# A change to a kernel

A Trainium2 kernel in raw Bass. Each change is traced through the code before it is run; then its result is given, and at the end why.

## The inputs

The reference program's inputs, by name, type and shape:

~~~text
L0_attn_video: float32 [8, 512, 128]
L0_attn_Wq: float32 [128, 128]
L0_attn_bq: float32 [128]
L0_attn_Wk: float32 [128, 128]
L0_attn_bk: float32 [128]
L0_attn_Wv: float32 [128, 128]
L0_attn_bv: float32 [128]
L0_attn_Wo: float32 [128, 128]
L0_attn_bo: float32 [128]
L0_attn_proj: float32 [32, 8]
L0_attn_W1: float32 [512, 128]
L0_attn_b1: float32 [512]
L0_attn_W2: float32 [128, 512]
L0_attn_b2: float32 [128]
L0_attn_g2: float32 [128]
L0_attn_be2: float32 [128]
L0_attn_g3: float32 [128]
L0_attn_be3: float32 [128]
L0_ffn_gate_W: float32 [8, 128]
L0_ffn_gate_b: float32 [8]
L0_ffn_wi_W: float32 [512, 128]
L0_ffn_wi_b: float32 [512]
L0_ffn_wo_W: float32 [128, 512]
L0_ffn_wo_b: float32 [128]
L0_ffn_lora_A: float32 [8, 4, 128]
L0_ffn_lora_B: float32 [8, 512, 4]
L0_c: float32 [8, 128]
L0_wmod: float32 [128, 768]
L1_attn_wq: float32 [128, 1024]
L1_attn_wk: float32 [128, 1024]
L1_attn_wv: float32 [128, 1024]
L1_attn_wo: float32 [1024, 128]
L1_attn_W1: float32 [16, 64, 64]
L1_attn_b1: float32 [16, 1, 64]
L1_attn_theta: float32 [16, 64, 1]
L1_attn_theta_bias: float32 [16, 1, 1]
L1_attn_alpha: float32 [64]
L1_attn_gamma: float32 [16, 1, 64]
L1_attn_beta: float32 [16, 1, 64]
L1_ffn_W_r: float32 [128, 128]
L1_ffn_W_k: float32 [128, 128]
L1_ffn_W_v: float32 [128, 128]
L1_ffn_mu_r: float32 [128]
L1_ffn_mu_k: float32 [128]
L1_c: float32 [8, 128]
L1_wmod: float32 [128, 768]
~~~

## The kernel

This version passes the check below. Parts that the changes do not touch are left out, as marked.

~~~python
from contextlib import ExitStack
import numpy as np
import concourse.bass as bass
from concourse import mybir
F32 = mybir.dt.float32
BF16 = mybir.dt.bfloat16
ALU = mybir.AluOpType
ACT = mybir.ActivationFunctionType
AX = mybir.AxisListType.X
B, N, D = 8, 512, 128
PAIRS = B // 2
T = N // 128
# ... lines 13 to 19 left out
H, HD, K = 16, 64, 64
NJ = N // K
HW = H * HD
HP = H // 2
HH = H // 2
# ... lines 25 to 30 stand in the diff
    where, at = {}, 0
    for name, width in spec:
        where[name] = (at, width)
        at += width
    return where, at
PACKS = {
# ... lines 37 to 44 left out
    "rows": [("bv", D), ("bo", D), ("b2", D), ("g3", D), ("be3", D), ("wo_b", D), ("gate_b", E), ("theta_bias", H)],
# ... lines 46 to 61 left out
(MIX_STATS, MIX_NORM, MIX_SHIFT, MIX_IN, MIX_OUT, N_MIX) = range(6)
SLOTS = 2 * NJ
ORDERS = {
# ... lines 65 to 71 left out
    "ACT": ("001110110010110011100111011000010111100100010010r1k0slka0vlsqqa0v1dkklae1vwdleavk11wq00ldkfefalvdqqewawkv0olff111dokqe"
            "avdlewkaw11qvq100dklfeav00dkl0ewafwvldoqf111kaqevl1000dkfw1aevdol0qwk0amfv0kfld0eqqoav0ewm1qkfdl001wae01vdlqfwaedqwvfo"
            "011e1fwdoews0ff1mm1srok10lkmmav0lqma0k1vldk1laevqdeka11vwwd00lqqafekdwvlfqaeqkvw1of0ldf11kaelqwvdmm11ae1kvq00ldkoawvf0"
            "0lde111wkfeav0qdlq1owafevkqwldf1e000kwadv0lof0kavl0eqfd0kq0eawolvqwd100kfemml1a0wvdqf1eaovm11fwqd01fdewews0s1ffo1mmr1k"
            "k0llaova01mmqvk0qld1ekamlvdewka11vq00ldkqlfawevdqfeakwwv1fol0qd11keaqlvfmmwdok11aev1l00dqkwavef00d0l111wfekavwdqoklfqa"
# ... lines 77 to 88 stand in the diff
BANKS = ("0123456710235467315607312546073461072534610725436071254360721543607215436027154360271543675467674567565764576746754654"
         "5674565764756475647564754675475675745745456456746546576576576576475746756475645746746547674654756746547564756745674567"
         "4565746654765747564574567546546547647547456476457645764567456456475465476456464567456576457657547654764576576547654765"
         "4754764565456745657645747546745745745745764764756745674567465767654764567467456456456456764567567567457465475675475764"
         "5764574574567456465745657465746576476564764674675475475474567454657645645475647565467467465746574654764576476545765467"
# ... lines 94 to 100 left out
}
def turns(engine):
    taken = dict.fromkeys(PER_TOKEN, 0)
    for what in ORDERS[engine]:
        pair, step = divmod(taken[what], PER_TOKEN[what])
# ... lines 106 to 117 stand in the diff
        def sb(name, shape, dtype=F32):
            return ctx.enter_context(nc.sbuf_tensor(name, shape, dtype))
        def new_sem(name):
            return ctx.enter_context(nc.semaphore(name))
        ps = ctx.enter_context(nc.psum_tensor("ps", [128, 8, 512], F32))
# ... lines 123 to 127 left out
        cT = tile["cols"][:, 0:2 * B].rearrange("p (l b) -> p l b", l=2)
# ... lines 129 to 144 left out
        w_theta = sb("w_theta", [128, H])
# ... lines 146 to 149 left out
        w_first = sb("w_first", [C, 2, HH, HD])
# ... lines 151 to 154 left out
        gg3 = sb("gg3", [128, 2, 2, D])
        x = sb("x", [128, 2, T, D])
        L = []
        for u in range(2):
            tiles = sb(f"tiles{u}", [128, 6, N])
# ... lines 160 to 166 stand in the diff
                big=rows_, ek=sb(f"ek{u}", [128, T, G, 129]), kmax=sb(f"kmax{u}", [128, T, H0]),
                kmx=sb(f"kmx{u}", [128, H0]), stab=sb(f"stab{u}", [H0, 1]), sd=sb(f"sd{u}", [H0, H0]),
                ctx=sb(f"ctx{u}", [128, 2, G, 32]), y=sb(f"y{u}", [128, T, D]),
                lg=sb(f"lg{u}", [128, T, E]), lm=sb(f"lm{u}", [128, T]), eq=sb(f"eq{u}", [128, T, E]),
                um=sb(f"um{u}", [128, T, 2 * E * R]), umT=sb(f"umT{u}", [128, N]),
            ))
            L[u]["rden"] = L[u]["qmax"]
            L[u]["numT"] = tiles[:, 0, :]
        xc_pair = sb("xc", [128, 2, NJ, D])
        h3_pair = sb("h3", [128, 2, NJ, 2, K])
        w_sb_t = sb("w_sb", [128, 2, 2, HH, HD])
        w_sb = w_sb_t[0:C]
        kT1_t = sb("keys1", [128, H, 2 * K])
        kT1 = kT1_t[0:C]
        qT1_t = sb("queries1", [128, H, 2 * K])
        qT1 = qT1_t[0:C]
        k_tok = sb("k_tok", [128, HW])
# ... lines 184 to 200 stand in the diff
        h4_flat, diff_flat = (t[:, :, :, :].rearrange("p j b t -> p (j b t)") for t in (h4, diff))
        kact = hat6[:, :, :].rearrange("p j d -> p (j d)")
        r_sb = h4_flat
        compose = w_sb_t[:, :, :, :, :].rearrange("p f b h d -> p (f b h d)")
# ... lines 205 to 210 left out
        s_w0 = k_sc[0:C, :, 0:HD]
        gam_bet = zq_sqq[0:2 * 32 + 1, 0:HW]
        s_part = zq_sqq[0:2 * 32 + 1, HW:HW + HW // 2].bitcast(BF16)
        s_sum = h3_pair[0:C, 0, :, :, :].rearrange("p j b t -> p (j b t)")[:, 0:HW // 2].rearrange("p (h d) -> p h d", h=H)
        s_wmod = zq_sqq[:, 0:12 * D]
        s_mask = xc_pair[:, 0, 0:FEAT // D, :].rearrange("p j d -> p (j d)")
        s_sig = mix_r[:, 0:2 * B].rearrange("p (l b) -> p l b", l=2)
        s_gate = mix_r[:, 64:64 + 8 * B].rearrange("p (n k b) -> p n k b", n=2, k=4)
        s_mean = mix_k[0:C, 0:H]
        names = [f"{n}_{u}" for n in PER_BATCH for u in range(2)] + PER_PAIR
        names += [f"filled_{i}" for i in range(8)] + [f"drained_{i}" for i in range(8)]
        S = {n: new_sem(n) for n in names}
        x_loaded = [new_sem(f"x_loaded_{u}") for u in range(2)]
        out_stored = new_sem("out_stored")
        pool_set, dve_set, act_set, pe_set = (new_sem(n) for n in ("pool_set", "dve_set", "act_set", "pe_set"))
        set_step = new_sem("set_step")
        loads = {
# ... lines 228 to 231 left out
            "ttt": [(tile["ttt"][:, :], a["ttt"]), (s_wv, a["wv1"]), (s_gam_bet, a["gam_bet_rows"].partition_broadcast(128)),
                    (s_the, a["theta"].partition_broadcast(128)), (s_w0, a["w0"].rearrange("c (h d) -> c h d", h=H))],
# ... lines 234 to 239 left out
        LEVELS = HD.bit_length() - 1
# ... lines 241 to 251 left out
        def _(pe):
# ... lines 253 to 267 left out
            def ready(name):
                b, n = fills[name]
                pe.wait_ge(S[f"drained_{b}"], n)
            loaded(pe, "mod")
            pe.wait_ge(dve_set, 1)
            for n in range(12):
                last = mm(bank[7][:, n * B:(n + 1) * B], s_wmod[:, n * D:(n + 1) * D], s_sig[:, n // 6, :], start=True, stop=True)
# ... lines 275 to 277 left out
            def transposed_hat(name, p, u, sem):
                b = begin(f"{name}{u}_{p}")
                for t in range(T):
                    pe.wait_ge(S[f"{sem}_{u}"], T * p + t + 1)
                    last = nc.tensor.transpose(bank[b][:, t * 128:(t + 1) * 128], L[u]["hat"][:, t, :], ident[:, :])
                end(last, b)
            def layer0(p, step, u):
                l = L[u]
# ... lines 286 to 443 left out
            def predict(b, src, f):
                for h in range(HH * f, HH * (f + 1)):
                    for c in range(2):
                        last = mm(bank[b][64 * c:64 * c + 64, (h % HH) * HD:(h % HH + 1) * HD],
# ... lines 448 to 454 left out
            def start_state(f):
# ... lines 456 to 460 left out
                last.then_inc(S["w_started"], 1)
            def start(p):
                for u in range(2):
                    ready(f"h3T{u}_{p}")
                b = begin(f"rate_{p}")
                for j in range(NJ):
                    last = mm(bank[b][:, j * H:(j + 1) * H], chunk(p, j), w_theta[:, :], start=True, stop=True)
# ... lines 468 to 477 left out
            def slot(what, p, s):
                p, s, j, f, g, hs, cols = slot_of(p, s)
# ... lines 480 to 484 left out
                elif what == "a":
                    b = begin(f"z_{g}")
                    pe.wait_ge(S["w_ready"], (SLOTS + 2) * p + s + 1)
# ... lines 488 to 493 left out
                elif what == "d":
                    pe.wait_ge(S["k_scaled"], g + 1)
                    pe.wait_ge(S["grad_ready"], g + 1)
                    for h in range(HH):
                        for c in range(2):
                            last = mm(bank[2 * f + c][0:C, h * HD:(h + 1) * HD], k_sc[64 * c:64 * c + 64, HH * f + h, :],
                                      grad[64 * c:64 * c + 64, h, :], start=False, stop=(h == HH - 1), skip_group_check=True)
                    last.then_inc(S["dw_done"], 1)
# ... lines 502 to 506 left out
                elif what == "e":
                    b = begin(f"zq_{g}")
                    pe.wait_ge(S["w_ready"], (SLOTS + 2) * p + s + 3)
                    ready(f"qT_{g}")
                    predict(b, qT1, f)
                elif what == "f":
                    turned(f"zT_{g}", zq_hat[:, cols], lambda: pe.wait_ge(S["zq_ready"], g + 1))
# ... lines 514 to 523 left out
            def mixing(p, step):
# ... lines 525 to 528 left out
                elif step == MIX_NORM:
                    b = begin(f"h4_{n}")
                    pe.wait_ge(S["ln6_hat"], n + 1)
# ... lines 532 to 534 left out
                elif step == MIX_IN:
                    pe.wait_ge(S["mix_ready"], 2 * n + 2)
                    b = begin(f"key_{n}")
                    end(mm(bank[b], w_kf[:, :], mix_k[:, :], start=True, stop=True), b)
                    b = begin(f"r_{n}")
# ... lines 540 to 542 left out
                elif step == MIX_OUT:
                    b = begin(f"val_{n}")
                    pe.wait_ge(S["key_ready"], n + 1)
# ... lines 546 to 571 left out
            return bank[b]
        def drained(name):
            return S[f"drained_{fills[name][0]}"]
        def ready(eng, name):
            b, n = fills[name]
# ... lines 577 to 590 stand in the diff
            def modulated(name, dst, shift, scl_):
                src = filled(act, name)
                nc.scalar.activation(dst, src, ACT.Identity, bias=shift, scale=scl_)\
                   .then_inc(drained(name), 1)
            def layer0(p, step, u):
                l, c = L[u], 2 * p + u
# ... lines 597 to 599 left out
                elif step == QKV:
                    for name, dst, dst2, bias in (("qT", "qT", "q2", b_q0), ("kT", "kT", "k2", b_k0)):
                        src = filled(act, f"{name}{u}_{p}")
                        nc.scalar.activation(l[dst][:, :], src, ACT.Identity, bias=bias[:, :])
                        nc.scalar.activation(l[dst2][:, :], src, ACT.Square, bias=bias[:, :]).then_inc(drained(f"{name}{u}_{p}"), 1)
                    src = filled(act, f"gates{u}_{p}")
                    nc.scalar.copy(g_ab0[:, u, :, :].rearrange("p k d -> p (k d)"), src[:, 0:2 * D]).then_inc(drained(f"gates{u}_{p}"), 1)
                elif step == K_MAX:
                    for n in range(2):
                        for r in range(2):
                            src = filled(act, f"xk{u}{n}{r}_{p}").rearrange("p (t g f) -> p t g f", t=2, g=2)
                            nc.scalar.copy(l["ek"][:, 2 * n:2 * n + 2, 2 * r:2 * r + 2, 0:128], src).then_inc(drained(f"xk{u}{n}{r}_{p}"), 1)
                elif step == STABLE:
                    for t in range(T):
                        for r in range(2):
                            ready(act, f"xq{u}{t // 2}{r}_{p}")
                        nc.scalar.activation(l["big"][:, t, :], l["big"][:, t, :], ACT.Exp).then_inc(S[f"q_exp_{u}"], 1)
                elif step == Q_FEATURES:
                    ready(act, f"kb{u}_{p}")
                    for g in range(G):
                        src = filled(act, f"fq{u}{g}_{p}")
                        nc.scalar.activation(l["qf"][:, g, :], src, ACT.Identity, bias=EPS_K).then_inc(drained(f"fq{u}{g}_{p}"), 1)
                    src = filled(act, f"ctxT{u}_{p}")
                    nc.scalar.copy(l["ctx"][:, :, :, :].rearrange("p n g d -> p (n g d)"), src[:, 0:256]).then_inc(drained(f"ctxT{u}_{p}"), 1)
                elif step == K_FEATURES:
                    for t in range(T):
# ... lines 626 to 629 left out
                        nc.scalar.activation(l["ek"][:, t, :, 0:128], l["ek"][:, t, :, 0:128], ACT.Exp).then_inc(S[f"k_exp_{u}"], 1)
                elif step == ATTEND:
                    src = filled(act, f"den{u}_{p}")
                    nc.scalar.copy(l["y"][:, :, :].rearrange("p t d -> p (t d)"), src).then_inc(drained(f"den{u}_{p}"), 1)
                    filled(act, f"num{u}_{p}")
                    nc.scalar.copy(l["numT"], bank[fills[f"num{u}_{p}"][0]]).then_inc(drained(f"num{u}_{p}"), 1)
                elif step == LN2:
                    modulated(f"x1T{u}_{p}", l["kT"][:, :], be2[:, :], g2[:, :])
                elif step in (FF1, EXPERT1):
                    name, bias = ("f1", b_1) if step == FF1 else ("f2", b_i)
                    for f in range(NF):
                        src = filled(act, f"{name}{u}{f}_{p}")
                        nc.scalar.activation(l["big"][:, f, :], src, ACT.Relu, bias=bias[:, f:f + 1]).then_inc(drained(f"{name}{u}{f}_{p}"), 1)
                elif step == LN4:
                    modulated(f"h2T{u}_{p}", l["hT"][:, :], mod_all[:, 3, c:c + 1], mod_all[:, 4, c:c + 1])
                elif step == LORA:
                    src = filled(act, f"umT{u}_{p}")
                    nc.scalar.copy(l["umT"][0:2 * E * R, :], src[0:2 * E * R, :]).then_inc(drained(f"umT{u}_{p}"), 1)
                elif step == LN5:
# ... lines 649 to 651 left out
                        filled(act, f"o{NJ - 1}_{p - 2}")
                    src = filled(act, f"h3T{u}_{p}")
                    nc.scalar.activation(h3_pair[:, p % 2, :, u, :], src.rearrange("p (j t) -> p j t", j=NJ), ACT.Identity,
                                         bias=mod_all[:, 6, c:c + 1], scale=mod_all[:, 7, c:c + 1]).then_inc(drained(f"h3T{u}_{p}"), 1)
# ... lines 656 to 662 stand in the diff
                nc.scalar.copy(w_sb[:, f, :, :, :].rearrange("p b h d -> p b (h d)"), first).then_inc(S["w_ready"], 1)
            def state(f):
                nc.scalar.copy(w_sb[:, f, :, :, :].rearrange("p b h d -> p (b h d)"),
                               ps[0:C, 2 * f:2 * f + 2, :].rearrange("p a c -> p (a c)")).then_inc(S["w_ready"], 1)
            def split_heads(key, dst, f):
                src = filled(act, key).rearrange("p (g t) -> p g t", g=4)
                d = dst[0:HD, HH * f:HH * (f + 1), :].rearrange("p (g e) t -> p g e t", e=2)
                nc.scalar.copy(d[:, :, 0, :], src[0:HD])
# ... lines 671 to 677 stand in the diff
                nc.scalar.copy(g_att[:, p % 2, :], src[:, 0:D]).then_inc(drained(f"g_att_{p}"), 1)
                if p == 0:
                    src = filled(act, "compose")
                    nc.scalar.copy(w_qo[:, :], src[:, 0:D])
                    nc.scalar.copy(bc_out1[:, :], src[:, D:2 * D]).then_inc(drained("compose"), 1)
            def slot(what, p, s):
                p, s, j, f, g, hs, cols = slot_of(p, s)
                if what == "k":
                    src = filled(act, f"k1_{g}")
                    if g >= 2:
                        act.wait_ge(S["k_scaled"], g - 1)
                    nc.scalar.copy(k_tok[:, cols], src).then_inc(drained(f"k1_{g}"), 1)
                elif what == "l":
                    split_heads(f"kT_{g}", kT1, f)
                elif what == "a":
                    src = filled(act, f"z_{g}")
                    if g:
                        act.wait_ge(S["z_var"], g)
# ... lines 696 to 702 stand in the diff
                elif what == "q":
                    split_heads(f"qT_{g}", qT1, f)
                elif what == "e":
                    src = filled(act, f"zq_{g}")
                    if g:
                        act.wait_ge(S["zq_var"], g)
                    nc.scalar.activation(sqq, src, ACT.Square).then_inc(S["zq_squared"], 1)
# ... lines 710 to 716 stand in the diff
            def attended(p, j):
                src = filled(act, f"o{j}_{p}")
                if NJ * p + j >= 2:
                    act.wait_ge(S["x_ttt"], NJ * p + j - 1)
                nc.scalar.copy(att1[:, j % 2, :], src[:, 0:D]).then_inc(drained(f"o{j}_{p}"), 1)
            def mixing(p, step):
                half, step = divmod(step, N_MIX)
# ... lines 724 to 730 stand in the diff
                elif step == MIX_NORM:
                    src = filled(act, f"h4_{n}").rearrange("p (j b t) -> p j b t", j=4, b=2)
                    nc.scalar.activation(h4[:, :, 0, :], src[:, :, 0, :], ACT.Identity,
                                         bias=mod_all[:, 9, 2 * p:2 * p + 1], scale=mod_all[:, 10, 2 * p:2 * p + 1])
                    nc.scalar.activation(h4[:, :, 1, :], src[:, :, 1, :], ACT.Identity,
                                         bias=mod_all[:, 9, 2 * p + 1:2 * p + 2], scale=mod_all[:, 10, 2 * p + 1:2 * p + 2]).then_inc(drained(f"h4_{n}"), 1)
                elif step == MIX_IN:
                    src = filled(act, f"key_{n}")
                    nc.scalar.activation(kact, src, ACT.Relu).then_inc(drained(f"key_{n}"), 1)
# ... lines 740 to 746 stand in the diff
                elif what == "r":
                    start(p)
                elif what == "s":
                    if p == 0:
                        act.wait_ge(S["w_started"], step + 1)
                        state(step)
                    else:
                        act.wait_ge(S["dw_done"], SLOTS * p - 1 + step)
# ... lines 755 to 763 left out
        def _(dve):
            V = nc.vector
            steps = [0]
            def counted(ins, sem):
                steps[0] += 1
                ins.then_inc(sem, 1)
                return steps[0]
            set_steps = [0]
            def link0(ins):
                set_steps[0] += 1
                ins.then_inc(set_step, 1)
                dve.wait_ge(set_step, set_steps[0])
            def go_on(ins):
                return counted(ins, S["dve_step"])
            def settled(n):
                dve.wait_ge(S["dve_step"], n)
            def link(ins):
                settled(go_on(ins))
            def over(ap, n):
                return ap.unsqueeze(1).broadcast_to([128, n, D])
            def norm_stats(name, u, src):
                l = L[u]
                for t in range(T):
                    n = go_on(V.bn_stats(l["stats"][:, t, :], src[:, t, :]))
                settled(n)
                for t in range(T):
                    last = V.bn_aggr(l["mv"][:, t, :], l["stats"][:, t, :])
# ... lines 791 to 798 stand in the diff
            def add_row(name, p, u, row):
                src = filled(dve, f"{name}{u}_{p}").rearrange("p (t d) -> p t d", t=T)
                V.tensor_tensor(L[u]["y"][:, :, :], src, over(row[:, :], T), ALU.add).then_inc(drained(f"{name}{u}_{p}"), 1)
# ... lines 802 to 807 stand in the diff
                norm_stats("ln1", u, x[:, u, :, :])
            link0(V.tensor_tensor(rate[:, :], token_rate, alpha, ALU.add))
            link0(V.tensor_scalar(rate[:, :], rate[:, :], 0.0, -ROOT_HD / HD, ALU.max, ALU.mult))
            V.tensor_scalar(mu_r, mu_r, -1.0, None, ALU.add)
            V.tensor_scalar(mu_k, mu_k, -1.0, None, ALU.add)
# ... lines 813 to 815 left out
            link0(V.tensor_copy(mod_all[:, :, :].rearrange("p k b -> p (k b)"), bank[7][:, 0:12 * B]))
            of3 = mod_all[:, :, :].rearrange("p (g three) b -> p g three b", three=3)
            V.tensor_scalar(of3[:, :, 1, :], of3[:, :, 1, :], 1.0, None, ALU.add)
            gv, sign, size = of3[:, :, 2, :], s_gate[:, 0, :, :], s_gate[:, 1, :, :]
            V.tensor_scalar(sign, gv, 0.0, 2.0, ALU.is_ge, ALU.mult)
            link0(V.tensor_scalar(size, gv, -1.0, None, ALU.mult))
            link0(V.tensor_tensor(size, size, gv, ALU.max))
            link0(V.tensor_scalar(size, size, 0.25, None, ALU.max))
            last = V.scalar_tensor_tensor(gv, sign, -1.0, size, ALU.add, ALU.mult)
# ... lines 825 to 831 left out
            def layer0(p, step, u):
                l = L[u]
# ... lines 834 to 841 left out
                elif step == QKV:
                    src = filled(dve, f"v{u}_{p}").rearrange("p (t d) -> p t d", t=T)
                    V.tensor_tensor(l["v"][:, :, :], src, over(bc_v0[:, :], T), ALU.add).then_inc(drained(f"v{u}_{p}"), 1)
                    ready(dve, f"gates{u}_{p}")
                    V.tensor_tensor(gg3[:, u, 0, :], g_ab0[:, u, 0, :], bc_g3[:, :], ALU.mult)
                    link(V.tensor_tensor(gg3[:, u, 1, :], g_ab0[:, u, 0, :], bc_be3[:, :], ALU.mult))
                    go_on(V.tensor_tensor(g_ab0[:, u, 0, :], g_ab0[:, u, 1, :], bc_wo[:, :], ALU.mult))
                elif step == Q_SHIFT:
                    src = filled(dve, f"dq{u}_{p}")
                    V.tensor_copy(l["qd"][:, :, :].rearrange("p t h -> p (t h)"), src[:, 0:T * H0]).then_inc(drained(f"dq{u}_{p}"), 1)
                    for n in range(2):
                        for r in range(2):
                            ts, hr = slice(2 * n, 2 * n + 2), slice(8 * r, 8 * r + 8)
                            src = filled(dve, f"xq{u}{n}{r}_{p}").rearrange("p (t h m) -> p t h m", t=2, h=H0 // 2)
                            link(V.tensor_reduce(l["qmax"][:, ts, hr], src, AX, ALU.max))
                            if n == 0 and r == 0:
                                ready(dve, f"dq{u}_{p}")
                            link(V.tensor_tensor(l["qmax"][:, ts, hr], l["qmax"][:, ts, hr], l["qd"][:, ts, hr], ALU.add))
                            V.tensor_tensor(l["big"][:, ts, 256 * r:256 * (r + 1)].rearrange("p t (h m) -> p t h m", m=M), src,
                                            l["qmax"][:, ts, hr].unsqueeze(3).broadcast_to([128, 2, H0 // 2, M]), ALU.subtract)\
                             .then_inc(drained(f"xq{u}{n}{r}_{p}"), 1)
                elif step == K_MAX:
                    for t in range(T):
                        for r in range(2):
                            ready(dve, f"xk{u}{t // 2}{r}_{p}")
                        n = go_on(V.tensor_reduce(l["kmax"][:, t, :].rearrange("p (g h) -> p g h", g=G), l["ek"][:, t, :, 0:128].rearrange("p g (h m) -> p g h m", m=M), AX, ALU.max))
                    settled(n)
                    V.tensor_reduce(l["kmx"][:, :], l["kmax"][:, :, :].rearrange("p t h -> p h t"), AX, ALU.max).then_inc(S[f"k_max_ready_{u}"], 1)
                elif step == STABLE:
                    src = filled(dve, f"kmT{u}_{p}")
                    V.tensor_reduce(l["stab"][:, :], src[0:H0, 0:128], AX, ALU.max).then_inc(drained(f"kmT{u}_{p}"), 1)
                    ready(dve, f"kmT{u}_{p}")
                    V.tensor_scalar(l["sd"][:, :], ident[0:H0, 0:H0], l["stab"][:, :], None, ALU.mult).then_inc(S[f"k_stab_ready_{u}"], 1)
                elif step == K_SHIFT:
                    shift = filled(dve, f"kb{u}_{p}")[:, 0:T * H0].rearrange("p (t g h) -> p t g h", t=T, g=G)
                    for t in range(T):
                        e = l["ek"][:, t, :, 0:128].rearrange("p g (h m) -> p g h m", m=M)
                        off = shift[:, t].unsqueeze(3).broadcast_to([128, G, H0 // G, M])
                        if t < T - 1:
                            V.tensor_tensor(e, e, off, ALU.subtract).then_inc(S[f"k_shifted_{u}"], 1)
                        else:
                            V.tensor_tensor(e, e, off, ALU.subtract).then_inc(drained(f"kb{u}_{p}"), 1)
                elif step == CONTEXT:
                    loaded(dve, "attn2")
                    src = filled(dve, f"ctx{u}_{p}")
                    V.scalar_tensor_tensor(l["y"][:, 0, :], src[:, 0:128], src[:, 128:129], ctx_mask, ALU.add, ALU.mult)
                    V.scalar_tensor_tensor(l["y"][:, 1, :], src[:, 256:384], src[:, 384:385], ctx_mask, ALU.add, ALU.mult).then_inc(drained(f"ctx{u}_{p}"), 1)
                elif step == ATTN_T:
                    src = filled(dve, f"denT{u}_{p}").rearrange("p (t h e) -> p t h e", t=T, e=DH)
                    link(V.reciprocal(l["rden"][:, :, :], src[:, :, :, 0]))
                    V.tensor_copy(l["qT"][:, :].rearrange("p (c e) -> p c e", e=DH),
                                  l["rden"][:, :, :].rearrange("p t h -> p (t h)").unsqueeze(2).broadcast_to([128, T * H0, DH])).then_inc(drained(f"denT{u}_{p}"), 1)
                elif step == ATTN_N:
                    src = filled(dve, f"rden{u}_{p}")
                    ready(dve, f"num{u}_{p}")
                    V.tensor_tensor(l["q2"][:, :], l["numT"], src, ALU.mult).then_inc(drained(f"rden{u}_{p}"), 1)
                    biased[u] = go_on(V.tensor_tensor(x[:, u, :, :], x[:, u, :, :], over(gg3[:, u, 1, :], T), ALU.add))
# ... lines 899 to 902 left out
                    norm_apply("ln2", p, u, l["y"])
                elif step == FF2:
                    add_row("y2", p, u, bc_b2)
                    norm_stats("ln3", u, l["y"])
                elif step == LN3:
# ... lines 908 to 915 stand in the diff
                    settled(n)
                    norm_stats("ln4", u, x[:, u, :, :])
                elif step == LN4:
                    norm_apply("ln4", p, u, x[:, u, :, :])
                elif step == GATE:
# ... lines 921 to 923 left out
                    link(V.tensor_tensor(lg, src[:, :, 0:E], bc_gate[:, :].unsqueeze(1).broadcast_to([128, T, E]), ALU.add))
                    link(V.tensor_reduce(lm[:, :], lg, AX, ALU.max))
                    link(V.tensor_tensor(eq, lg, lm[:, :].unsqueeze(2).broadcast_to([128, T, E]), ALU.is_ge))
                    link(V.tensor_tensor(eq, eq, first[:, :].unsqueeze(1).broadcast_to([128, T, E]), ALU.mult))
                    link(V.tensor_reduce(lm[:, :], eq, AX, ALU.max))
                    link(V.tensor_tensor(eq, eq, lm[:, :].unsqueeze(2).broadcast_to([128, T, E]), ALU.is_equal))
# ... lines 930 to 934 left out
                    last.then_inc(drained(f"gate{u}_{p}"), 1)
                elif step == EXPERT1:
                    dve.wait_ge(S[f"ln4_hat_{u}"], T * (p + 1))
                    biased[u] = go_on(V.tensor_tensor(x[:, u, :, :], x[:, u, :, :], over(g_ab0[:, u, 0, :], T), ALU.add))
                elif step == EXPERT2:
                    src = filled(dve, f"y3{u}_{p}").rearrange("p (t d) -> p t d", t=T)
                    V.tensor_tensor(l["y"][:, :, :], src, over(g_ab0[:, u, 1, :], T), ALU.mult).then_inc(drained(f"y3{u}_{p}"), 1)
                    ready(dve, f"y3{u}_{p}")
                    settled(biased[u])
                    V.tensor_tensor(x[:, u, :, :], x[:, u, :, :], l["y"][:, :, :], ALU.add).then_inc(S[f"x_layer0_{u}"], 1)
# ... lines 945 to 950 left out
            def per_head(ap):
                return ap.unsqueeze(2).broadcast_to([ap.shape[0], HH, HD])
            half_way = [0, 0]
            def slot(what, p, s):
                p, s, j, f, g, hs, cols = slot_of(p, s)
                if what == "a":
# ... lines 957 to 964 stand in the diff
                    dve.wait_ge(S["g_hat"], g + 1)
                    V.tensor_tensor(gbase[:, cols], gbase[:, cols], filled(dve, f"t1_{g}"), ALU.add).then_inc(drained(f"t1_{g}"), 1)
                    ready(dve, f"t1_{g}")
                    ready(dve, f"z_{g}")
                    half_way[0] = go_on(V.tensor_tensor(tmp[:, :], gbase[:, cols], zhat[:, cols], ALU.mult))
                    half_way[1] = go_on(V.tensor_reduce(c12[:, f, 0, :], heads(gbase[:, cols]), AX, ALU.add))
                elif what == "c":
                    settled(half_way[0])
                    link(V.tensor_reduce(c12[:, f, 1, :], heads(tmp[:, :]), AX, ALU.add))
                    link(V.tensor_tensor(heads(tmp[:, :]), heads(zhat[:, cols]), per_head(c12[:, f, 1, :]), ALU.mult))
                    V.tensor_tensor(gbase[:, cols], gbase[:, cols], tmp[:, :], ALU.subtract).then_inc(S["grad_base"], 1)
                    settled(half_way[1])
                    dve.wait_ge(S["grad_base"], g + 1)
                    if g:
                        dve.wait_ge(S["dw_done"], g)
                    V.scalar_tensor_tensor(grad[:, :, :], per_head(c12[:, f, 0, :]), -1.0 / HD, heads(gbase[:, cols]), ALU.mult, ALU.add).then_inc(S["grad_ready"], 1)
# ... lines 981 to 995 stand in the diff
                n = 2 * p + half
                xh = xc_pair[:, p % 2, 4 * half:4 * half + 4, :]
                if step == MIX_STATS:
                    dve.wait_ge(S["x_ttt"], NJ * p + 4 * half + 4)
                    for j in range(4):
                        k = go_on(V.bn_stats(stats6[:, j, :], xh[:, j, :]))
                    settled(k)
                    for j in range(4):
# ... lines 1004 to 1011 stand in the diff
                elif step == MIX_SHIFT:
                    ready(dve, f"h4_{n}")
                    V.tensor_tensor(diff[:, :, :, 1:K], h4[:, :, :, 1:K], h4[:, :, :, 0:K - 1], ALU.subtract)
                    V.tensor_tensor(diff[:, 1:4, :, 0], h4[:, 1:4, :, 0], h4[:, 0:3, :, K - 1], ALU.subtract)
                    if half == 0:
                        V.tensor_copy(diff[:, 0, :, 0], h4[:, 0, :, 0])
                        link(V.tensor_copy(h4_last[:, :], h4[:, 3, :, K - 1]))
                    else:
# ... lines 1020 to 1028 stand in the diff
                    o3 = diff_flat.rearrange("p (j d) -> p j d", j=4)
                    link(V.tensor_tensor(o3, o3, over(g_mix[:, :], 4), ALU.mult))
                    V.tensor_tensor(xh, xh, o3, ALU.add).then_inc(S["x_final"], 1)
            for what, p, step in turns("DVE"):
                if what in "01":
                    layer0(p, step, int(what))
                elif what == "r":
# ... lines 1036 to 1042 stand in the diff
            def load(name):
                for dst, src in loads[name]:
                    sp.dma_start(dst, src).then_inc(loaded_sem[name], 16)
            def load_x(p):
                for u in range(2):
# ... lines 1048 to 1050 left out
            def move_x(p):
                if p >= 2:
                    sp.wait_ge(out_stored, 64 * (p - 1))
                for b in range(2):
                    sp.wait_ge(S[f"x_layer0_{b}"], p + 1)
                    for odd in range(2):
                        sp.dma_start(xc_pair[64 * b:64 * b + 64, p % 2, :, :].rearrange("p (t o) d -> p t o d", o=2)[:, :, odd, :],
                                     x[64 * odd:64 * odd + 64, b, :, :]).then_inc(S["x_moved"], 16)
                sp.wait_ge(S["x_moved"], 64 * (p + 1))
            def store(p, half):
                sp.wait_ge(S["x_final"], 2 * p + half + 1)
# ... lines 1062 to 1080 left out
        def _(pool):
# ... lines 1082 to 1087 left out
            for t, value in ((ones[:, :], 1.0), (L[0]["ek"][:, :, :, 128:129], EPS_K), (L[1]["ek"][:, :, :, 128:129], EPS_K)):
# ... lines 1089 to 1099 left out
            then_all(tt(w_t1[:, n], w_k1[:, n], s_wv[:, n], ALU.subtract) for n in quarters)
# ... lines 1101 to 1107 left out
            for n in range(3):
                row = slice(32 * n, 32 * n + 1)
                if n < 2:
                    then_all(P.tensor_copy(s_part[:, n4], gam_bet[:, n4]) for n4 in quarters)
                    then(P.tensor_copy(target_bias[row, :], s_part[row]))
                    then_all(tt(gam_bet[:, n4], gam_bet[:, n4], s_part[:, n4], ALU.subtract) for n4 in quarters)
# ... lines 1114 to 1116 left out
            th = s_the.rearrange("p (h d) -> p h d", h=H)
            w = HD // 2
            while w > 1:
                then(tt(th[:, :, 0:w], th[:, :, 0:w], th[:, :, w:2 * w], ALU.add))
                w //= 2
            then(tt(w_theta[:, 0:H].unsqueeze(2), th[:, :, 0:1], th[:, :, 1:2], ALU.add))
            w = HD // 2
            then(tt(s_sum, s_w0[:, :, 0:w], s_w0[:, :, w:2 * w], ALU.add))
            while w > 2:
                w //= 2
                then(tt(s_sum[:, :, 0:w], s_sum[:, :, 0:w], s_sum[:, :, w:2 * w], ALU.add))
            then(tt(s_mean[:, :].unsqueeze(2), s_sum[:, :, 0:1], s_sum[:, :, 1:2], ALU.add))
            then(P.tensor_scalar(s_mean[:, :], s_mean[:, :], 1.0 / HD, None, ALU.mult))
            heads4 = [slice(4 * n, 4 * n + 4) for n in range(4)]
            then_all(tt(w_first[:, n // 2, 4 * (n % 2):4 * (n % 2) + 4, :], s_w0[:, heads4[n], :],
                        s_mean[:, heads4[n]].unsqueeze(2).broadcast_to([C, 4, HD]), ALU.subtract) for n in range(4))
# ... lines 1133 to 1135 left out
            then_all(P.memset(t[HD:C, 4 * n:4 * n + 4, :], 1.0) for t in (kT1, qT1) for n in range(4))
# ... lines 1137 to 1139 left out
            def per_head(ap):
                return ap.unsqueeze(2).broadcast_to([128, HH, HD])
            def slot(what, p, s):
                p, s, j, f, g, hs, cols = slot_of(p, s)
                if what == "z":
                    if g >= 2:
                        pool.wait_ge(S["grad_ready"], g - 1)
                    ready(pool, f"z_{g}")
                    P.tensor_tensor(gbase[:, cols], zhat[:, cols], gamma2[:, cols], ALU.mult).then_inc(S["g_hat"], 1)
                    ready(pool, f"k1_{g}")
                    pool.wait_ge(S["scale_ready"], g + 1)
                    P.tensor_tensor(k_sc[:, hs, 0:HD], heads(k_tok[:, cols]), per_head(scl[:, hs]), ALU.mult)
                    P.tensor_copy(k_sc[:, hs, HD:C], scl[:, hs].unsqueeze(2)).then_inc(S["k_scaled"], 1)
                elif what == "y":
                    ready(pool, f"zq_{g}")
                    pool.wait_ge(S["zq_inv"], g + 1)
                    P.tensor_tensor(heads(zq_hat[:, cols]), heads(zq_hat[:, cols]), per_head(qinv[:, hs]), ALU.mult).then_inc(S["zq_ready"], 1)
            def attended(p, j):
                ready(pool, f"o{j}_{p}")
                n, at = NJ * p + j, att1[:, j % 2, :]
                P.tensor_tensor(at, at, bc_out1[:, :], ALU.add).then_inc(S["att_step"], 1)
                pool.wait_ge(S["att_step"], 2 * n + 1)
                ready(pool, f"g_att_{p}")
                P.tensor_tensor(at, at, g_att[:, p % 2, :], ALU.mult).then_inc(S["att_step"], 1)
                pool.wait_ge(S["att_step"], 2 * n + 2)
                if j == 0:
                    pool.wait_ge(S["x_moved"], 64 * (p + 1))
                to = xc_pair[:, p % 2, j, :]
                P.tensor_tensor(to, to, at, ALU.add).then_inc(S["x_ttt"], 1)
# ... lines 1169 to 1173 left out
def laid_out(i):
# ... lines 1175 to 1200 left out
    w0 = np.concatenate([v["L1_attn_W1"].transpose(1, 0, 2).reshape(HD, HW), row("L1_attn_b1")])
# ... lines 1202 to 1212 left out
~~~

## The check

Each version is built for the chip and then run in the instruction-level simulator with its race detector on. The run must end, and the outputs must be finite and agree with the reference within bounds. A version can fail by a data race, a semaphore race, a deadlock, NaN or inf, wrong values, a read of memory that it has not written, or a refusal by the build. The simulator fills memory that was never written with NaN and refuses most reads of bytes that still belong to an earlier tile.

## Change 1, to the kernel above

~~~diff
--- before.py
+++ after.py
@@ -25,6 +25,7 @@
 HALF = HH * HD
 C = HD + 1
 EPS_K, LN_EPS, TTT_EPS = 1e-4, 1e-5, 1e-6
+EXP_MOST = 1e30
 NORM = DH ** -0.25
 ROOT_HD = 8.0
 def views(spec):
@@ -77,12 +78,11 @@
             "elvf1dqk1000oawewvd0lf0eavkk0ql0dwfaeqv0wqd1fokmm00le1al0v1dfwqe11aovfwmq0d1dfewews1fo01fmmkrlavkqlskaovdlqmmaklvdewaq"
             "mvekqldakwvedflkwfaevoqlqwdfkealvfdmmawkoveldwqqfakveldqwfaevkldwqoakvfedlfwqaevkldowqavekdwlkfafevqdmmlkofeawvqmdwflq"
             "aewvodfqfewdefwmmfoommmmmm"),
-    "DVE": ("111110001001001100111111000000111110011000001100r1001azbca0z0bcea1z1yazbecy0bc0a1zee1yay0bcz1bcaze11yebaycz111bc00aze1"
-            "bce000ayz10bcy1az0bec0yazembcyamz000b0caezye1101ba1cyezbceay0001yzebc011ymey11mmr10m01amzbac0z0bca1ez1bcaezy1bcyaemz0a"
-            "1ye0zbcy10bcae11zybc111eaz1bc00ayz1beca1z000ybec0yaez0bce0yazymmbmcaz000e0bc0ayez1100b1ycea1zbcya1mze0ybc0mey11ey111r0"
-            "mm01azambc0z0mbcea1z1bcayez0bc0yaez1ea1yzbcy1b0em11aczbcayez111b1c00aezy1bce0001yaz0byca0zbec0ayezmmybcmaze000byc0ae11"
-            "z01bcya1mze1bcyaez000b11cyme0eyy11rmmazbcazmbcamzebaczyebcayzebmyaczeybcazebcayzebcayzemmbcayzebcayzebcayzebcayzebcayz"
-            "emmbcayzebcyeayzbceymeymmmmmmm"),
+    "DVE": ("111110001001001100111111000000111110011000001100r1001azbca0z0bcea1z1azbec0bc0a1zee1a0bcz1bcaze11ebacz111bc00aze1bce000"
+             "az10bc1az0bec0azembcamz000b0caeze1101ba1cezbcea0001zebc011me11mmr10m01amzbac0z0bca1ez1bcaez1bcaemz0a1e0zbc10bcae11zbc1"
+             "11eaz1bc00az1beca1z000bec0aez0bce0azmmbmcaz000e0bc0aez1100b1cea1zbca1mze0bc0me11e111r0mm01azambc0z0mbcea1z1bcaez0bc0ae"
+             "z1ea1zbc1b0em11aczbcaez111b1c00aez1bce0001az0bca0zbec0aezmmbcmaze000bc0ae11z01bca1mze1bcaez000b11cme0e11rmmazbcazmbcam"
+             "zebaczebcazebmaczebcazebcazebcazemmbcazebcazebcazebcazebcazemmbcazebceazbcememmmmmmm"),
     "POOL": ("zzzyyzzyyzzoyyzozyzyzyoozyzyzyzyozoyyyoozzzyzyzyyzzyozozyzyyzoyzozyyzyzyzyyyoooozzzyzyzyyzzyzozyoyzyzoyzoyzyzyzyzyooyy"
              "ozozzzyyzyzyzyzoyzyzooyzzyyzoyzyzoyyzyyooo"),
 }
@@ -106,12 +106,13 @@
         taken[what] += 1
         yield what, pair, step
     assert all(n in (0, PAIRS * PER_TOKEN[what]) for what, n in taken.items()), taken
-PER_BATCH = [f"ln{n}_{what}" for n in range(1, 6) for what in ("var", "std", "hat")]
+PER_BATCH = [f"ln{n}_{what}" for n in range(1, 6) for what in ("var", "inv", "hat")]
 PER_BATCH += ["k_max_ready", "k_stab_ready", "k_shifted", "k_exp", "q_exp", "x_layer0"]
 PER_PAIR = [
     "x_moved", "dve_step", "rate_sig", "w_started",
-    "w_ready", "z_squared", "z_var", "z_std", "scale_ready", "g_hat", "grad_base", "grad_ready", "k_scaled", "dw_done",
-    "zq_squared", "zq_inv", "zq_ready", "att_step", "zq_var", "zq_std", "ln6_var", "ln6_std", "ln6_hat", "mix_ready", "key_ready", "x_ttt", "x_final",
+    "w_ready", "z_squared", "z_var", "z_inv", "scale_ready", "g_hat", "grad_base", "grad_ready", "k_scaled", "dw_done",
+    "zq_squared", "zq_inv", "zq_ready", "att_step", "zq_var", "ln6_var", "ln6_inv", "ln6_hat", "mix_ready", "key_ready", "x_ttt", "x_final",
+    "logged", "r_shifted", "r_logged", "r_done",
 ]
 def build(nc, a, out):
     with ExitStack() as ctx:
@@ -160,7 +161,7 @@
             rows_ = sb(f"feats{u}", [128, 4, 512])
             L.append(dict(
                 tiles=tiles, feats=rows_,
-                stats=sb(f"stats{u}", [128, T, 6]), mv=sb(f"mv{u}", [128, T, 2]), std=sb(f"std{u}", [128, T]),
+                stats=sb(f"stats{u}", [128, T, 6]), mv=sb(f"mv{u}", [128, T, 2]), log=sb(f"log{u}", [128, T]),
                 inv=sb(f"inv{u}", [128, T]), hat=tiles[:, 0, :].rearrange("p (t d) -> p t d", t=T), hT=tiles[:, 1, :],
                 qT=tiles[:, 2, :], q2=tiles[:, 3, :], kT=tiles[:, 4, :], k2=tiles[:, 5, :],
                 v=sb(f"v{u}", [128, T, D]), qmax=sb(f"qmax{u}", [128, T, H0]), qd=sb(f"qd{u}", [128, T, H0]), qf=tiles[:, 2:6, :],
@@ -184,17 +185,17 @@
         k_sc = sb("k_sc", [128, H, C])
         eta = sb("eta", [128, NJ, H])
         sq, tmp = sb("sq", [128, HALF]), sb("tmp", [128, HALF])
-        ssum, zstd, zinv, scl = (sb(n, [128, H]) for n in ("ssum", "zstd", "zinv", "scl"))
+        ssum, zlog, zinv, scl = (sb(n, [128, H]) for n in ("ssum", "zlog", "zinv", "scl"))
         zhat, gbase = (sb(n, [128, HW]) for n in ("zhat", "gbase"))
         c12 = sb("c12", [128, 2, 2, HH])
         grad = sb("grad", [128, HH, HD])
-        qsum, qstd, qinv = (sb(n, [128, H]) for n in ("qsum", "qstd", "qinv"))
+        qsum, qlog, qinv = (sb(n, [128, H]) for n in ("qsum", "qlog", "qinv"))
         att1 = sb("att1", [128, 2, D])
         zq_sqq = sb("zq_sqq", [128, HW + HALF])
         zq_hat, sqq = zq_sqq[:, 0:HW], zq_sqq[:, HW:HW + HALF]
         zT = sb("zT", [128, HP, 2 * K])
         stats6, mv6 = sb("stats6", [128, 4, 6]), sb("mv6", [128, 4, 2])
-        std6, inv6 = sb("std6", [128, 4]), sb("inv6", [128, 4])
+        log6, inv6 = sb("log6", [128, 4]), sb("inv6", [128, 4])
         hat6, h4, diff = sb("hat6", [128, 4, D]), sb("h4", [128, 4, 2, K]), sb("diff", [128, 4, 2, K])
         mix_r, mix_k = sb("mix_r", [128, 512]), sb("mix_k", [128, 512])
         h4_last = sb("h4_last", [128, 2])
@@ -577,14 +578,18 @@
             eng.wait_ge(S[f"drained_{b}"], n)
         @block.scalar
         def _(act):
+            nc.scalar.preload_act_table_set("natural_log_exp_and_others")
             loaded(act, "mod")
-            nc.scalar.activation(s_sig[:, :, :], cT, ACT.Sigmoid).then_inc(act_set, 1)
-            def root(name, src, dst, u=None, scale=1.0, eps=LN_EPS):
-                key = name if u is None else f"{name}_{u}"
-                nc.scalar.activation(dst, src, ACT.Sqrt, bias=eps, scale=scale).then_inc(S[key], 1)
+            nc.scalar.activation(s_sig[:, :, :], cT, ACT.Exp, scale=-1.0).then_inc(act_set, 1)
+            logs = [0]
+            def inverse_root(src, log, dst, sem, scale=1.0, eps=LN_EPS):
+                nc.scalar.activation(log, src, ACT.Ln, bias=eps, scale=scale).then_inc(S["logged"], 1)
+                logs[0] += 1
+                act.wait_ge(S["logged"], logs[0])
+                nc.scalar.activation(dst, log, ACT.Exp, scale=-0.5).then_inc(sem, 1)
             for u in range(2):
                 act.wait_ge(S[f"ln1_var_{u}"], 1)
-                root("ln1_std", L[u]["mv"][:, :, 1], L[u]["std"][:, :], u)
+                inverse_root(L[u]["mv"][:, :, 1], L[u]["log"][:, :], L[u]["inv"][:, :], S[f"ln1_inv_{u}"])
             loaded(act, "attn")
             act.wait_ge(dve_set, 2)
             act.wait_ge(pool_set, N_LAYER0_SET)
@@ -656,7 +661,7 @@
                 if step in roots and (p or step != LN1_STATS):
                     name = roots[step]
                     act.wait_ge(S[f"{name}_var_{u}"], p + 1)
-                    root(f"{name}_std", l["mv"][:, :, 1], l["std"][:, :], u)
+                    inverse_root(l["mv"][:, :, 1], l["log"][:, :], l["inv"][:, :], S[f"{name}_inv_{u}"])
             def state0(f):
                 first = w_first[:, f, :, :].rearrange("p h d -> p (h d)").unsqueeze(1).broadcast_to([C, 2, HALF])
                 nc.scalar.copy(ps[0:C, 2 * f:2 * f + 2, :], first)
@@ -671,7 +676,7 @@
                 nc.scalar.copy(d[:, :, 1, :], src[HD:128]).then_inc(drained(key), 1)
             def start(p):
                 ready(act, f"rate_{p}")
-                nc.scalar.activation(eta[:, :, :], eta[:, :, :], ACT.Sigmoid).then_inc(S["rate_sig"], 1)
+                nc.scalar.activation(eta[:, :, :], eta[:, :, :], ACT.Exp, scale=-1.0).then_inc(S["rate_sig"], 1)
                 src = filled(act, f"g_att_{p}")
                 if p >= 2:
                     act.wait_ge(S["x_ttt"], NJ * (p - 1))
@@ -696,7 +701,9 @@
                     nc.scalar.activation(sq[:, :], src, ACT.Square).then_inc(S["z_squared"], 1)
                 elif what == "v":
                     act.wait_ge(S["z_var"], g + 1)
-                    nc.scalar.activation(zstd[:, hs], ssum[:, hs], ACT.Sqrt, bias=TTT_EPS * HD).then_inc(S["z_std"], 1)
+                    if g >= 2:
+                        act.wait_ge(S["scale_ready"], g - 1)
+                    inverse_root(ssum[:, hs], zlog[:, hs], zinv[:, hs], S["z_inv"], eps=TTT_EPS * HD)
                 elif what == "d":
                     act.wait_ge(S["dw_done"], g + 1)
                     state(f)
@@ -710,7 +717,9 @@
                     nc.scalar.copy(zq_hat[:, cols], src).then_inc(drained(f"zq_{g}"), 1)
                 elif what == "w":
                     act.wait_ge(S["zq_var"], g + 1)
-                    nc.scalar.activation(qstd[:, hs], qsum[:, hs], ACT.Sqrt, bias=TTT_EPS, scale=1.0 / HD).then_inc(S["zq_std"], 1)
+                    if g >= 2:
+                        act.wait_ge(S["zq_ready"], g - 1)
+                    inverse_root(qsum[:, hs], qlog[:, hs], qinv[:, hs], S["zq_inv"], scale=1.0 / HD, eps=TTT_EPS)
                 elif what == "f":
                     src = filled(act, f"zT_{g}")
                     nc.scalar.copy(zT[:, 4 * f:4 * f + 4, :].rearrange("p g t -> p (g t)"), src).then_inc(drained(f"zT_{g}"), 1)
@@ -724,7 +733,7 @@
                 n = 2 * p + half
                 if step == MIX_STATS:
                     act.wait_ge(S["ln6_var"], n + 1)
-                    nc.scalar.activation(std6[:, :], mv6[:, :, 1], ACT.Sqrt, bias=LN_EPS).then_inc(S["ln6_std"], 1)
+                    inverse_root(mv6[:, :, 1], log6[:, :], inv6[:, :], S["ln6_inv"])
                     if half == 0:
                         src = filled(act, f"g_mix_{p}")
                         nc.scalar.copy(g_mix[:, :], src[:, 0:D]).then_inc(drained(f"g_mix_{p}"), 1)
@@ -740,7 +749,12 @@
                     ready(act, f"key_{n}")
                     nc.scalar.activation(kact, kact, ACT.Square).then_inc(S["key_ready"], 1)
                     src = filled(act, f"r_{n}")
-                    nc.scalar.activation(r_sb, src, ACT.Sigmoid).then_inc(drained(f"r_{n}"), 1)
+                    nc.scalar.activation(r_sb, src, ACT.Exp, scale=-1.0).then_inc(drained(f"r_{n}"), 1)
+                elif step == MIX_OUT:
+                    act.wait_ge(S["r_shifted"], n + 1)
+                    nc.scalar.activation(r_sb, r_sb, ACT.Ln).then_inc(S["r_logged"], 1)
+                    act.wait_ge(S["r_logged"], n + 1)
+                    nc.scalar.activation(r_sb, r_sb, ACT.Exp, scale=-1.0).then_inc(S["r_done"], 1)
             for what, p, step in turns("ACT"):
                 if what in "01":
                     layer0(p, step, int(what))
@@ -791,8 +805,7 @@
                 last.then_inc(S[f"{name}_var_{u}"], 1)
             def norm_apply(name, p, u, src):
                 l = L[u]
-                dve.wait_ge(S[f"{name}_std_{u}"], p + 1)
-                link(V.reciprocal(l["inv"][:, :], l["std"][:, :]))
+                dve.wait_ge(S[f"{name}_inv_{u}"], p + 1)
                 for t in range(T):
                     V.tensor_scalar(l["hat"][:, t, :], src[:, t, :], l["mv"][:, t, 0:1], l["inv"][:, t:t + 1],
                                     ALU.subtract, ALU.mult).then_inc(S[f"{name}_hat_{u}"], 1)
@@ -802,6 +815,8 @@
                 ready(dve, f"{name}{u}_{p}")
             loaded(dve, "mod")
             dve.wait_ge(act_set, 1)
+            link0(V.tensor_scalar(s_sig[:, :, :], s_sig[:, :, :], EXP_MOST, 1.0, ALU.min, ALU.add))
+            link0(V.reciprocal(s_sig[:, :, :], s_sig[:, :, :]))
             V.tensor_tensor(s_sig[:, :, :], cT, s_sig[:, :, :], ALU.mult).then_inc(dve_set, 1)
             for u in range(2):
                 dve.wait_ge(x_loaded[u], 16)
@@ -908,8 +923,7 @@
                     dve.wait_ge(S[f"ln3_var_{u}"], p + 1)
                     for t in range(T):
                         V.scalar_tensor_tensor(l["y"][:, t, :], l["y"][:, t, :], l["mv"][:, t, 0:1], gg3[:, u, 0, :], ALU.subtract, ALU.mult)
-                    dve.wait_ge(S[f"ln3_std_{u}"], p + 1)
-                    link(V.reciprocal(l["inv"][:, :], l["std"][:, :]))
+                    dve.wait_ge(S[f"ln3_inv_{u}"], p + 1)
                     settled(biased[u])
                     for t in range(T):
                         n = go_on(V.scalar_tensor_tensor(x[:, u, t, :], l["y"][:, t, :], l["inv"][:, t:t + 1], x[:, u, t, :], ALU.mult, ALU.add))
@@ -957,8 +971,7 @@
                     dve.wait_ge(S["z_squared"], g + 1)
                     V.tensor_reduce(ssum[:, hs], heads(sq[:, :]), AX, ALU.add).then_inc(S["z_var"], 1)
                 elif what == "z":
-                    dve.wait_ge(S["z_std"], g + 1)
-                    link(V.reciprocal(zinv[:, hs], zstd[:, hs]))
+                    dve.wait_ge(S["z_inv"], g + 1)
                     V.tensor_tensor(heads(zhat[:, cols]), heads(filled(dve, f"z_{g}")), per_head(zinv[:, hs]), ALU.mult).then_inc(drained(f"z_{g}"), 1)
                     V.tensor_tensor(scl[:, hs], zinv[:, hs], eta[:, j, hs], ALU.mult).then_inc(S["scale_ready"], 1)
                 elif what == "b":
@@ -981,15 +994,14 @@
                 elif what == "e":
                     dve.wait_ge(S["zq_squared"], g + 1)
                     V.tensor_reduce(qsum[:, hs], heads(sqq), AX, ALU.add).then_inc(S["zq_var"], 1)
-                elif what == "y":
-                    dve.wait_ge(S["zq_std"], g + 1)
-                    V.reciprocal(qinv[:, hs], qstd[:, hs]).then_inc(S["zq_inv"], 1)
             def start(p):
                 if p == 0:
                     dve.wait_ge(pool_set, N_POOL_SET)
                 src = filled(dve, f"rate_{p}")[:, 0:NJ * H].rearrange("p (j h) -> p j h", j=NJ)
                 V.tensor_tensor(eta[:, :, :], src, bc_tb[:, :].unsqueeze(1).broadcast_to([128, NJ, H]), ALU.add).then_inc(drained(f"rate_{p}"), 1)
                 dve.wait_ge(S["rate_sig"], p + 1)
+                link(V.tensor_scalar(eta[:, :, :], eta[:, :, :], EXP_MOST, 1.0, ALU.min, ALU.add))
+                link(V.reciprocal(eta[:, :, :], eta[:, :, :]))
                 link(V.tensor_scalar(eta[:, :, :], eta[:, :, :], rate[:, :], None, ALU.mult))
             def mixing(p, step):
                 half, step = divmod(step, N_MIX)
@@ -1004,8 +1016,7 @@
                         last = V.bn_aggr(mv6[:, j, :], stats6[:, j, :])
                     last.then_inc(S["ln6_var"], 1)
                 elif step == MIX_NORM:
-                    dve.wait_ge(S["ln6_std"], n + 1)
-                    link(V.reciprocal(inv6[:, :], std6[:, :]))
+                    dve.wait_ge(S["ln6_inv"], n + 1)
                     for j in range(4):
                         last = V.tensor_scalar(hat6[:, j, :], xh[:, j, :], mv6[:, j, 0:1], inv6[:, j:j + 1], ALU.subtract, ALU.mult)
                     last.then_inc(S["ln6_hat"], 1)
@@ -1020,9 +1031,12 @@
                         link(V.tensor_tensor(diff[:, 0, :, 0], h4[:, 0, :, 0], h4_last[:, :], ALU.subtract))
                     V.scalar_tensor_tensor(mix_k[:, :], diff_flat, mu_k[:, :], h4_flat, ALU.mult, ALU.add).then_inc(S["mix_ready"], 1)
                     V.scalar_tensor_tensor(mix_r[:, :], diff_flat, mu_r[:, :], h4_flat, ALU.mult, ALU.add).then_inc(S["mix_ready"], 1)
-                elif step == MIX_OUT:
+                elif step == MIX_IN:
                     dve.wait_ge(S["mix_ready"], 2 * n + 2)
                     ready(dve, f"r_{n}")
+                    V.tensor_scalar(r_sb, r_sb, EXP_MOST, 1.0, ALU.min, ALU.add).then_inc(S["r_shifted"], 1)
+                elif step == MIX_OUT:
+                    dve.wait_ge(S["r_done"], n + 1)
                     V.tensor_tensor(diff_flat, filled(dve, f"val_{n}"), r_sb, ALU.mult).then_inc(drained(f"val_{n}"), 1)
                     ready(dve, f"val_{n}")
                     ready(dve, f"g_mix_{p}")
@@ -1036,7 +1050,7 @@
                     start(p)
                 elif what == "m":
                     mixing(p, step)
-                elif what in "azbcey":
+                elif what in "azbce":
                     slot(what, p, step)
         @block.sync
         def _(sp):
~~~

### Trace

1. The diff, hunk by hunk.
- `EXP_MOST` is added.
- The DVE order string loses its `y` tokens. No ACT or POOL line has a plus or minus.
- Semaphores: `*_std` become `*_inv`, `zq_std` goes, and `logged`, `r_shifted`, `r_logged`, `r_done` are added.
- Buffers: `std`, `zstd`, `qstd`, `std6` become `log`, `zlog`, `qlog`, `log6`, with the same shapes.
- ACT prologue: a table preload, then `s_sig` by Exp, then `inverse_root` (Ln, wait `logged`, Exp).
- ACT layer0 norms, `v`, `w` and MIX_STATS use it. `eta` and `r_sb` use Exp(-x). ACT MIX_OUT gains Ln and Exp on `r_sb`.
- DVE: the reciprocals go from `norm_apply`, LN3, `z`, `y` and MIX_NORM. Min/add/reciprocal are added for `s_sig` and `eta`. MIX_IN gains a min/add on `r_sb`. MIX_OUT now waits `r_done`.

2. Prologue. Is `s_sig` ordered? ACT raises `act_set` to 1, and DVE waits for 1. The clamp/add and the reciprocal each go through `link0`, which waits on `set_step`, then the product raises `dve_set`. PE's `pe.wait_ge(dve_set, 1)` still follows the product. The Trainium skill warns that back-to-back DVE instructions do not make a read-after-write safe; the two `link0` waits supply that.

3. `inverse_root`. Is the Exp reading `log` before the Ln has landed? `logs[0]` goes 1, 2, 3 and so on, and the wait asks for that exact count on a semaphore only ACT raises. Closed. The Trainium skill lists a set named `natural_log_exp_and_others` holding both functions, so the switch between Ln and Exp needs no further table load.

4. `inv` reuse. ACT rewrites `l["inv"]` at the next norm. For ln3, DVE's reads end with `settled(n)` before `norm_stats("ln4", ...)` raises `ln4_var`, which ACT awaits. For ln2 and ln4 the hat goes through PE to ACT's `modulated` before the next inverse. No overlap there.

5. `zinv[:, hs]`. The halves presumably alternate with g (the body of `slot_of` is left out). At g = 0 and 1 there is no wait. At g = 2 ACT waits `scale_ready` ≥ 1, the mark of slot 0's last reader; at g = 63 it waits for 62, slot 61's mark. The zhat reader precedes that mark on DVE, whose queue the Trainium skill calls strict FIFO. `qinv`: ACT waits `zq_ready` ≥ g - 1, raised by POOL's multiply, and POOL waits `zq_inv` ≥ g + 1, now raised by ACT. Both directions are covered.

6. `eta`. DVE writes it and raises the drain of `rate_p`. ACT waits `ready(act, f"rate_{p}")`, applies Exp and raises `rate_sig`. DVE waits p + 1, then links clamp, reciprocal and multiply. A large finite Exp result would be cut to 1e30 before the add. The values are sound.

7. Mixing, data side. `r_sb` is `h4_flat`. ACT MIX_IN writes Exp(-r) after `r_n`'s fill, and DVE MIX_IN waits `ready(dve, f"r_{n}")` before adding 1. ACT MIX_OUT waits `r_shifted` ≥ n + 1, takes Ln, waits `r_logged`, takes Exp, and raises `r_done`. DVE MIX_OUT waits for it. Apart from the clamp, the steps chain to the formula exp(-ln(1 + e^-r)).

8. Mixing, order side. Two steps that previously held no work on their engine now carry waits: MIX_IN on DVE and MIX_OUT on ACT. Do the unchanged order strings still allow them? `range(6)` gives MIX_STATS 0, NORM 1, SHIFT 2, IN 3, OUT 4, N_MIX 5, so the fifth `m` of a pair is MIX_OUT of half 0.

9. DVE tokens, pair 0. The first string line has no `m` and one `r` (pair 0). The second line has `azembcamz000`, giving m0 and m1, and later `zebc011me11mmr10m01am`: m2 after `011`, then m3 and m4 adjacent, then `r`. That `r` is the second, so it is `start(1)`. DVE therefore runs MIX_OUT(0) directly before `start(1)`. The old string, `011ymey11mmr10m`, has the same order.

10. ACT tokens, pair 0. Line one has no `m` and one `r`. Line two has `0amfv` (m0) and `0ewm1` (m1). Line three reads `011e1fwdoews0ff1mm1srok10lkmmav`: m2 and m3, then `1`, `s`, `r`, `o`, `k`, `1`, `0`, `l`, `k`, and only then m4 and m5. The `r` between m3 and m4 is the second, `start(1)`. ACT therefore reaches MIX_OUT(0) after its `start(1)`.

11. Run both queues from there.
- ACT m3 finishes: `r_0` drained. DVE m3 adds 1 and raises `r_shifted` to 1.
- DVE m4 executes `dve.wait_ge(S["r_done"], n + 1)`, that is `r_done` ≥ 1. The count is 0; its only increment is in ACT's MIX_OUT branch, first run at ACT m4.
- ACT goes on through `1`, `s` and reaches `r`: `ready(act, f"rate_{p}")` with p = 1. That waits for the bank's drain count, and the drain of `rate_1` is raised by DVE's `V.tensor_tensor(eta[...], ...)` in `start(1)`, which follows DVE m4 in the queue.
- So DVE waits for ACT m4, ACT m4 sits behind ACT `r`, and ACT `r` waits for DVE `r`, which sits behind DVE m4.

12. Could something break the cycle? Could the drain count be met by another fill? `ready` takes `n` from `fills[name]`, and DVE relies on the same helper to know that a named drain is done, so `n` includes that fill's own drain. Even without it, DVE could not get past m4 until ACT did. Could the preceding version hang too? There, DVE m4 waited on `r_0`, drained by ACT m3, and on `val_0`, fed by `key_ready` from ACT m3; both lie before ACT's `r`. The new dependence on ACT m4 closes the loop. The tail of the ACT token loop is left out, but its printed head draws from `turns("ACT")` in string order.

13. Other places, briefly. Semaphores grow by three net names, and the removed `y` tokens satisfy `n in (0, ...)`. The renamed buffers keep their sizes. Nothing there fails earlier.

14. Weighing: every value and buffer hand-over checked is ordered. The cycle in step 11 depends on no timing, since both engines issue in the fixed string order, and it arises in the first pair. The forecast is a hang between DVE at MIX_OUT of pair 0 and ACT at `start(1)`.

Verdict before the run: it deadlocks (chance of passing: 4 in 100).

### Result

The version failed with a data race.

~~~text
RaceCondition: Single-core race (core 0)
READ(y1) without proper synchronization with prior op WRITE(y1) which is DVE instruction #143, but this READ is only synchronized with DVE instructions through #142.
Prior Instruction I-11191 : DVE TensorScalarPtr wait:S[ln3_var_1]>=1 out=[dt.float32@y1_set:[[512, 128], [1, 128]]] in=[dt.float32@y1_set:[[512, 128], [1, 128]], dt.float32@mv1_set:[[8, 128], [1, 1]], dt.float32@gg3_set+256:[[512, 128], [1, 128]]] op0=AluOpType.subtract reverse0=False op1=AluOpType.mult reverse1=False apply_transpose=False is_tensor_scalar_addr=False is_scalar_tensor_tensor=True is_tensor_tensor_scan=False negate_second_output=False 
Current Instruction I-11197 : DVE TensorScalarPtr wait:S[dve_step]>=38 out=[dt.float32@x_set+512:[[1024, 128], [1, 128]]] in=[dt.float32@y1_set:[[512, 128], [1, 128]], dt.float32@inv1_set:[[4, 128], [1, 1]], dt.float32@x_set+512:[[1024, 128], [1, 128]]] op0=AluOpType.mult reverse0=False op1=AluOpType.add reverse1=False apply_transpose=False is_tensor_scalar_addr=False is_scalar_tensor_tensor=True is_tensor_tensor_scan=False negate_second_output=False  update:S[dve_step]++1
~~~

## Why change 1 failed

Another version passed the same check. Against the failing version (the hunks that bear on the fault; 6 others are left out):

~~~diff
--- before.py
+++ after.py
@@ -749,11 +750,12 @@
                     ready(act, f"key_{n}")
                     nc.scalar.activation(kact, kact, ACT.Square).then_inc(S["key_ready"], 1)
                     src = filled(act, f"r_{n}")
-                    nc.scalar.activation(r_sb, src, ACT.Exp, scale=-1.0).then_inc(drained(f"r_{n}"), 1)
-                elif step == MIX_OUT:
-                    act.wait_ge(S["r_shifted"], n + 1)
-                    nc.scalar.activation(r_sb, r_sb, ACT.Ln).then_inc(S["r_logged"], 1)
-                    act.wait_ge(S["r_logged"], n + 1)
+                    nc.scalar.activation(r_sb, src, ACT.Relu, bias=-LOG_LEAST).then_inc(drained(f"r_{n}"), 1)
+                    ready(act, f"r_{n}")
+                    nc.scalar.activation(r_sb, r_sb, ACT.Exp, scale=-1.0, bias=-LOG_LEAST).then_inc(S["r_step"], 1)
+                    act.wait_ge(S["r_step"], 2 * n + 1)
+                    nc.scalar.activation(r_sb, r_sb, ACT.Ln, bias=1.0).then_inc(S["r_step"], 1)
+                    act.wait_ge(S["r_step"], 2 * n + 2)
                     nc.scalar.activation(r_sb, r_sb, ACT.Exp, scale=-1.0).then_inc(S["r_done"], 1)
             for what, p, step in turns("ACT"):
                 if what in "01":
@@ -922,7 +925,8 @@
                 elif step == LN3:
                     dve.wait_ge(S[f"ln3_var_{u}"], p + 1)
                     for t in range(T):
-                        V.scalar_tensor_tensor(l["y"][:, t, :], l["y"][:, t, :], l["mv"][:, t, 0:1], gg3[:, u, 0, :], ALU.subtract, ALU.mult)
+                        n = go_on(V.scalar_tensor_tensor(l["y"][:, t, :], l["y"][:, t, :], l["mv"][:, t, 0:1], gg3[:, u, 0, :], ALU.subtract, ALU.mult))
+                    settled(n)
                     dve.wait_ge(S[f"ln3_inv_{u}"], p + 1)
                     settled(biased[u])
                     for t in range(T):
@@ -1031,11 +1037,8 @@
                         link(V.tensor_tensor(diff[:, 0, :, 0], h4[:, 0, :, 0], h4_last[:, :], ALU.subtract))
                     V.scalar_tensor_tensor(mix_k[:, :], diff_flat, mu_k[:, :], h4_flat, ALU.mult, ALU.add).then_inc(S["mix_ready"], 1)
                     V.scalar_tensor_tensor(mix_r[:, :], diff_flat, mu_r[:, :], h4_flat, ALU.mult, ALU.add).then_inc(S["mix_ready"], 1)
-                elif step == MIX_IN:
+                elif step == MIX_OUT:
                     dve.wait_ge(S["mix_ready"], 2 * n + 2)
-                    ready(dve, f"r_{n}")
-                    V.tensor_scalar(r_sb, r_sb, EXP_MOST, 1.0, ALU.min, ALU.add).then_inc(S["r_shifted"], 1)
-                elif step == MIX_OUT:
                     dve.wait_ge(S["r_done"], n + 1)
                     V.tensor_tensor(diff_flat, filled(dve, f"val_{n}"), r_sb, ALU.mult).then_inc(drained(f"val_{n}"), 1)
                     ready(dve, f"val_{n}")
~~~

LN3 writes `l["y"]` four times (T = 4) with `V.scalar_tensor_tensor(l["y"][:, t, :], ...)`, none carrying an increment, then reads each `l["y"][:, t, :]` to update `x`. The passing kernel had `link(V.reciprocal(l["inv"][:, :], l["std"][:, :]))` in between. That reciprocal came after the writes on DVE, so waiting for its `dve_step` count also covered them. The change deletes it.

Two waits remain. `ln3_inv` is raised by ACT, which starts from `ln3_var`, raised before the writes. `settled(biased[u])` names an older count, evidently the `S[dve_step]>=38` on I-11197. So I-11191, DVE instruction #143 (t = 0, first pair, by `ln3_var_1` ≥ 1), is written while the read is ordered only through #142.

The rule behind the message: a same-engine read-after-write on DVE needs a wait or an explicit drain. The Trainium skill also says the DRAIN after every DVE op does not make one safe.

The repair's `n = go_on(...)` and `settled(n)` add a true ordering: a cure.

On a chip, three DVE instructions separate each write from its read, and the skill reports that one intervening op removed the staleness in its measured cases. Harm is therefore unlikely, but this pattern was not run there.

The trace in hindsight. Step 4 went wrong. It asked only whether `inv` was overwritten too early, and never listed what the deleted `link(V.reciprocal(l["inv"][:, :], l["std"][:, :]))` in LN3 had ordered besides `inv`. Following `y` would have shown four writes without increments, then reads behind only `ln3_inv` and `settled(biased[u])`. Step 13's "Nothing there fails earlier" and step 14's "every value and buffer hand-over checked is ordered" are therefore false as a survey.

The cycle of steps 9 to 12 recounts correctly: DVE has m3, m4, then the second `r`, while ACT has m3, that `r`, then m4. It is a second fault that was not run, since LN3 of the first pair comes earlier. The passing version lacks it: the whole `r_sb` chain up to `r_done` sits in ACT's MIX_IN, before ACT's `start(1)`, and DVE does no MIX_IN work.

To carry over. When a change removes a `link` along with its instruction, list every earlier same-engine access that its wait also covered, with or without an increment of its own, and find another wait or an explicit drain before each later access that conflicts with it. After finding a certain hang, still check code that runs earlier.
